# A change to a kernel

A Trainium2 kernel in raw Bass. Each change is traced through the code before it is run; then its result is given, and at the end why.

## The inputs

From the reference program:

~~~python
kernel_name = 'mk_recurrent_d1_jaxref_r4_f56dfe'
_drawn_inputs = setup_inputs
def setup_inputs(seed: int=0):
    np.random.seed(seed)
    _w = jnp.asarray
    def _L0_attn_setup():
        import jax, jax.numpy as jnp
        import numpy as np
        HEADS = 16
        key = jax.random.key(seed)
        ks = jax.random.split(key, 5)
        B, T, D = (2, 512, 512)
        s = 0.02
        return {'x': jax.random.normal(ks[0], (B, T, D), dtype=jnp.float32), 'Wq': jax.random.normal(ks[1], (D, D), dtype=jnp.float32) * s, 'Wk': jax.random.normal(ks[2], (D, D), dtype=jnp.float32) * s, 'Wv': jax.random.normal(ks[3], (D, D), dtype=jnp.float32) * s, 'Wo': jax.random.normal(ks[4], (D, D), dtype=jnp.float32) * s}
    _L0_attn_in = _L0_attn_setup()
    def _L0_ffn_setup():
        import jax, jax.numpy as jnp
        import numpy as np
        LN_EPS = 1e-05
        Q_EPS = 1e-05
        def ternary_quantize(w):
            scale = jnp.mean(jnp.abs(w))
            return jnp.clip(jnp.round(w / (scale + Q_EPS)), -1.0, 1.0)
        def layernorm(x, gamma, beta):
            mu = jnp.mean(x, axis=-1, keepdims=True)
            var = jnp.mean(jnp.square(x - mu), axis=-1, keepdims=True)
            return (x - mu) * jax.lax.rsqrt(var + LN_EPS) * gamma + beta
        key = jax.random.key(seed)
        k_x, k_w = jax.random.split(key)
        B, S, D_IN, D_OUT = (4, 512, 512, 512)
        x = jax.random.normal(k_x, (B, S, D_IN), dtype=jnp.float32)
        std = np.sqrt(2.0 / D_OUT).astype(np.float32)
        weight = jax.random.normal(k_w, (D_OUT, D_IN), dtype=jnp.float32) * std
        bias = jnp.zeros((D_OUT,), dtype=jnp.float32)
        ln_gamma = jnp.ones((D_IN,), dtype=jnp.float32)
        ln_beta = jnp.zeros((D_IN,), dtype=jnp.float32)
        return {'x': x, 'weight': weight, 'bias': bias, 'ln_gamma': ln_gamma, 'ln_beta': ln_beta}
    _L0_ffn_in = _L0_ffn_setup()
    _d = {'L0_attn_x': _L0_attn_in['x'], 'L0_attn_Wq': _L0_attn_in['Wq'], 'L0_attn_Wk': _L0_attn_in['Wk'], 'L0_attn_Wv': _L0_attn_in['Wv'], 'L0_attn_Wo': _L0_attn_in['Wo'], 'L0_ffn_weight': _L0_ffn_in['weight'], 'L0_ffn_bias': _L0_ffn_in['bias'], 'L0_ffn_ln_gamma': _L0_ffn_in['ln_gamma'], 'L0_ffn_ln_beta': _L0_ffn_in['ln_beta']}
    _x0 = _d['L0_attn_x']
    _d['L0_attn_x'] = jax.random.normal(jax.random.fold_in(jax.random.key(seed), 1), (2, 2048, 512), dtype=_x0.dtype)
    del _x0
    return _d
def setup_inputs(seed=0):
    import zlib
    import numpy as np
    out = dict(_drawn_inputs(seed))
    spreads = {'L0_ffn_bias': (0.0, 0.8), 'L0_ffn_ln_gamma': (1.0, 0.6), 'L0_ffn_ln_beta': (0.0, 0.8)}
    factors = {'L0_attn_Wq': 8.0, 'L0_attn_Wk': 8.0}
    for name, (base, spread) in spreads.items():
        noise = np.random.default_rng([zlib.crc32(name.encode()), seed]).standard_normal(out[name].shape)
        drawn = base * np.exp(spread * noise) if base else spread * noise
        out[name] = jnp.asarray(drawn.astype(out[name].dtype))
    for name, factor in factors.items():
        out[name] = (out[name] * factor).astype(out[name].dtype)
    return out
~~~

## The kernel

This version passes the check below. Parts that the changes do not touch are left out, as marked.

~~~python
from contextlib import ExitStack
import concourse.bass as bass
from concourse import mybir
F32 = mybir.dt.float32
F32R = mybir.dt.float32r
BF16 = mybir.dt.bfloat16
F16 = mybir.dt.float16
ACT = mybir.ActivationFunctionType
ALU = mybir.AluOpType
AX = mybir.AxisListType
P = 128
B, T, D, H = 2, 2048, 512, 16
DH = D // H
KT = D // P
HQ = P // DH
NQ = H // HQ
NQUAD = B * NQ
CW = 512
NCH = T // CW
CT = CW // P
NT = T // P
SCALE = float(T) ** -0.5
# ... lines 23 to 26 left out
NSTEP = sum(CT * c + CT for c in range(NCH))
STEPS = [(c, j) for c in range(NCH) for j in range(CT * c + CT)]
NPAIR = HQ // 2
START = 8
GROUPS = STEPS[::2]
NG = len(GROUPS)
FIRST = [GROUPS.index((c, 0)) for c in range(NCH)]
# ... lines 34 to 38 left out
def max_banks():
    banks = []
    for h in range(HQ):
        for i in range(NT):
            for f in range((i + 1) // CT):
                banks.append(([(h, i, f * CW, CW)], slice(h, h + 1), slice(i * MXC + f, i * MXC + f + 1)))
    for i in range(NT):
        w = (i + 1) % CT * P
        if w:
            slot = i * MXC + (i + 1) // CT
            heads = max(1, CW // w)
            for h in range(0, HQ, heads):
                banks.append(([(h + x, i, (i + 1) // CT * CW, w) for x in range(heads)], slice(h, h + heads), slice(slot, slot + 1)))
    return banks
def diagonal(seg):
    h, tile, k0, w = seg
    return k0 + w == (tile + 1) * P
def quarter_of(bank):
    return bank[0][0][1] // CT
MAXB = sorted(max_banks(), key=quarter_of)
NMB = len(MAXB)
ENDS = [sum(quarter_of(bank) <= q for bank in MAXB) for q in range(NCH)]
NLOW = ENDS[1]
def width(s):
    c, j = STEPS[s]
    return CW - max(0, j - CT * c) * P
def on_diagonal(s):
    c, j = STEPS[s]
    return j >= CT * c
def diagonals_before(s):
    return sum(on_diagonal(i) for i in range(s))
def summed(gr, last):
    c, j = GROUPS[gr]
    return not (last and c > 0 and j >= CT * c)
def summed_before(gr, last):
    return sum(summed(g, last) for g in range(gr))
# ... lines 75 to 84 stand in the diff
        order.append(("bank", q, k))
        if k + 1 in ENDS:
            due.append((len(order) + TURN_LAG, q, ENDS.index(k + 1)))
        if due and len(order) >= due[0][0]:
            order.append(("turn", *due.pop(0)[1:]))
    return order + [("turn", *d[1:]) for d in due]
def max_entries():
    early = max_order([(0, k) for k in range(NLOW)])
    pieces = [(0, 0, FIRST_STEPS, [(0, k) for k in range(NLOW, ENDS[2])]), (0, FIRST_STEPS, OWN_STEPS, [(0, k) for k in range(ENDS[2], NMB)])]
    for qn in range(NQUAD):
        if qn:
            pieces.append((qn, 0, OWN_STEPS, [(qn, k) for k in range(UPFRONT, NMB)]))
        pieces.append((qn, OWN_STEPS, NSTEP, [(qn + 1, k) for k in range(UPFRONT) if qn + 1 < NQUAD]))
    order = max_order([bank for piece in pieces for bank in piece[3]])
    shares, start = {}, 0
    for z, (qn, first, end, banks) in enumerate(pieces):
        upto = order.index(("bank", *banks[-1])) + 1 if banks else len(order)
# ... lines 102 to 111 stand in the diff
    return early + order, len(early), shares
ENTRIES, NEARLY, SHARES = max_entries()
def max_bank(n):
    return 1 + n % 2 if n < NEARLY else n % NBS
def used_before(n):
    held = [m for m in range(max(0, n - 2 * NBS), n) if max_bank(m) == max_bank(n)]
    return held[-1] if held else None
def banks_upto(n):
    return sum(e[0] == "bank" for e in ENTRIES[:n + 1])
def turns_upto(n):
    return sum(e[0] == "turn" for e in ENTRIES[:n + 1])
# ... lines 123 to 135 left out
def build(nc, x, Wq, Wk, Wv, Wo, Wf, bias, gamma, beta, out):
    top = ExitStack()
    with top:
# ... lines 139 to 144 left out
        q_hi = nc.dram_tensor("q_hi", [B * D, T], F32).ap()
        q_lo = nc.dram_tensor("q_lo", [B * D, T], F32).ap()
        k_hi = nc.dram_tensor("k_hi", [B * D, T], F32).ap()
        k_lo = nc.dram_tensor("k_lo", [B * D, T], F32).ap()
        v_quad = nc.dram_tensor("v_quad", [NQUAD * P, NT * P], F32).ap()
        v_cum = nc.dram_tensor("v_cum", [B * D, T], F32).ap()
        m_rows = nc.dram_tensor("m_rows", [NQUAD * NCH * HQ, CW], F32).ap()
        gate = nc.dram_tensor("gate", [B * T, D], F32).ap()
        num_t = nc.dram_tensor("num_t", [B * D, T], F32).ap()
        l_rows = nc.dram_tensor("l_rows", [B * H, T], F32).ap()
        r_rows = nc.dram_tensor("r_rows", [B * H, T], F32).ap()
# ... lines 156 to 161 left out
        ahead = sbuf(pa, "ahead", [P, 2 * P + 1], F32)
# ... lines 163 to 168 left out
        xh.append(sbuf(pa, "xh1", [P, KT, CW], F32R))
        xl.append(sbuf(pa, "xl1", [P, KT, CW], F32R))
# ... lines 171 to 197 left out
        acc = [[sbuf(pc, f"acc{i}_{p}", [P, 2, CW], F32) for p in range(NPAIR)] for i in range(2)]
        cum = [sbuf(pc, f"cum{i}", [P, CW], F32) for i in range(2)]
        E = [sbuf(pc, f"E{i}", [P, CW], F32) for i in range(2)]
        later = sbuf(pc, "later", [P, CW], F16)
        tot = sbuf(pc, "tot", [P, 1], F32)
        halves = [sbuf(pc, f"half{i}", [P, HQ, T // 2], F32R) for i in range(2)]
        Vs = [sbuf(pc, f"Vs{i}", [P, NT, P], F32) for i in range(2)]
        halves += [sbuf(pc, f"half{i}", [P, HQ, T // 2], F32R) for i in range(2, 8)]
# ... lines 206 to 218 left out
        gr = [sbuf(pd, f"gr{i}", [P, CT, D], F32) for i in range(2)]
# ... lines 220 to 222 left out
        lr = sbuf(pd, "lr", [P, H * T // P], F32)
# ... lines 224 to 227 left out
        at_half.append(sbuf(pd, "at_values", [P, 15 * 2 * P], F32))
# ... lines 229 to 232 left out
        at_half.append(sbuf(pd, "at_other", [P, 9 * 2 * P], F32))
# ... lines 234 to 253 left out
        P_full = sem("P_full")
# ... lines 255 to 260 left out
        xl_done = sem("xl_done")
# ... lines 262 to 265 left out
        yh_done = sem("yh_done")
# ... lines 267 to 270 left out
        vs_done = sem("vs_done")
# ... lines 272 to 284 left out
        cum_in = [sem(f"cum_in{i}") for i in range(2)]
        tot_in = sem("tot_in")
# ... lines 287 to 292 left out
        e_in = [sem(f"e_in{i}") for i in range(2)]
        S_full = sem("S_full")
        exp_done = sem("exp_done")
        pool_waited = sem("pool_waited")
# ... lines 297 to 300 left out
        later_done = sem("later_done")
        sum_done = sem("sum_done")
        L_full = sem("L_full")
        E_done = sem("E_done")
        sub_done = sem("sub_done")
        SE_done = sem("SE_done")
        NE_done = sem("NE_done")
# ... lines 308 to 331 left out
        AT_GATE, AT_KEYS, AT_VALUES, NPU = NQ, NQ + CT, 2 * NQ + CT, 2 * NQ + 2 * CT
        NCHUNK = B * NCH
        last_step = [STEPS.index((c, CT * c + CT - 1)) for c in range(NCH)]
        credited = [mrow_done, P_full, yl_done, V_full, vs_out, gs_done, cs_done, zb_done, carry_done, ost_done, lst_done, L_full, pv_done, sum_done, sel_done, later_done, SE_done, NE_done, exp_done, mx_done, sub_done, oo_done, sg_done, E_done,
                    *st_out, *gs_out, *cs_out, *ost_out, *lst_out, *oo_out, mul_done, al_done, D_full]
        block = top.enter_context(nc.Block())
        def phase_a_over(eng):
            for s in range(4):
                eng.wait_ge(st_out[s], START + NCHUNK * 2 * 32)
            eng.wait_ge(vs_out, START + NCHUNK * NQ * 16)
            for m in range(NQ):
                eng.wait_ge(cs_out[m], START + NCHUNK * 16)
            for s in range(2):
                eng.wait_ge(gs_out[s], START + NCHUNK * (CT // 2) * 16)
            eng.wait_ge(carry_done, START + NCHUNK * NQ)
            eng.wait_ge(T_full, KT + NCHUNK * KT)
            eng.wait_ge(V_full, START + NCHUNK * NQ)
            eng.wait_ge(P_full, START + NCHUNK * NPU)
        def attention_over(eng):
            for s in range(2):
                eng.wait_ge(ost_out[s], START + NQUAD * NCH // 2 * 16)
                eng.wait_ge(lst_out[s], START + NQUAD * NCH // 2 * 16)
            eng.wait_ge(L_full, START + NQUAD * NCH)
            eng.wait_ge(NE_done, START + NQUAD * NCH)
            eng.wait_ge(ost_done, START + NQUAD * NCH)
        def quads(body):
            for qn in range(NQUAD):
                body(qn, qn % 2, qn < NQUAD - 1, qn > 0)
        def numerators(b, c):
            return num_t[bass.ds(b * D, D), c * CW:(c + 1) * CW].rearrange("(k p) w -> p k w", p=P)
        all_banks = [bank[:] for bank in psM] + [bank[:] for bank in psS]
        WIDE = STEPS.index((3, 0)) * HQ
        def score_bank(n, last):
            return all_banks[(n - WIDE) % len(all_banks)] if last and n >= WIDE else psS[n % NBS][:]
        def weights(s, h):
            c, j = STEPS[s]
# ... lines 368 to 376 left out
        def chunks(body):
            for n in range(NCHUNK):
                body(n, n % NCH, n + 1 < NCHUNK)
        @block.sync
        def _(sp):
# ... lines 382 to 389 left out
            sp.dma_start(bias_b[:], bias.rearrange("(u n) -> u n", u=1).broadcast_to([P, D])).then_inc(bias_in, 16)
# ... lines 391 to 396 left out
            def load_half(qn, par, half):
                cols = slice(half * T // 2, (half + 1) * T // 2)
                def heads(a):
                    return a[bass.ds(qn * P, P), cols].rearrange("(h d) t -> d h t", d=DH)
                into = (kq_low, kq_high)[half][par]
                for g, (qa, ka) in enumerate(((q_hi, k_hi), (q_lo, k_hi), (q_hi, k_lo))):
                    rows = slice(g * DH, (g + 1) * DH)
                    sp.dma_start(Qs[par][half][rows].bitcast(F32), heads(qa)).then_inc(into, 16)
                    sp.dma_start(Ks[par][half][rows].bitcast(F32), heads(ka)).then_inc(into, 16)
            def load_ones(par, half):
                sp.dma_start(Ks[par][half][MROW:MROW + 1].bitcast(F32).rearrange("o h t -> o (h t)"),
                             ones[0:HQ * T // 2 // P, :]).then_inc(ones_in[par][half], 16)
            def load_values(qn, par):
                sp.dma_start(Vs[par][:], v_quad[bass.ds(qn * P, P), :].rearrange("p (j n) -> p j n", n=P)).then_inc(v_in[par], 16)
# ... lines 411 to 417 left out
            def load_chunk(m, c):
                i, cols = c % 2, slice(c * CW, (c + 1) * CW)
                sp.wait_ge(ost_out[i], START + (m * (NCH // 2) + c // 2) * 16)
                sp.dma_start(cum[i][:], v_cum[bass.ds(m * P, P), cols]).then_inc(cum_in[i], 16)
                if c == 0:
                    sp.wait_ge(sub_done, START + m * NCH)
                    sp.dma_start(tot[:], v_cum[bass.ds(m * P, P), T - 1:T],
                                 allow_slow_non_contiguous=True).then_inc(tot_in, 16)
                sp.wait_ge(lst_out[i], START + (m * (NCH // 2) + c // 2) * 16)
                sp.wait_ge(m0_out[c], (m + 1) * 16)
                for h in range(HQ):
                    sp.dma_start(E[i][h * DH:(h + 1) * DH, :],
                                 m_rows[bass.ds((NCH * m + c) * HQ + h, 1), :].broadcast_to([DH, CW])).then_inc(e_in[i], 16)
            def chunk(n, c, ahead):
# ... lines 432 to 437 left out
                    sp.wait_ge(lo_done, n * 2 * NQ + k + 1)
                    sp.dma_start(lo[rows, cols], st_lo[k % 4][:].bitcast(F32)).then_inc(st_out[k % 4], 16)
                for k in range(NQ):
                    store_parts(k)
                if n + 2 < NCHUNK:
                    load_x(n + 2)
# ... lines 444 to 449 stand in the diff
                    for k in range(4):
                        sp.wait_ge(st_out[k], START + 2 * 2 * 32)
                    sp.wait_ge(whi_done, 3)
                    sp.wait_ge(wlo_done, 3)
                    load_half(0, 0, 0)
                    load_ones(0, 0)
                if n == NCHUNK - 3:
# ... lines 457 to 467 stand in the diff
                    sp.dma_start(v_quad[bass.ds(b * D + m * P, P), cols].rearrange("p (j n) -> p j n", n=P),
                                 vs[:, :, m * P:(m + 1) * P]).then_inc(vs_out, 16)
                for m in range(NQ):
                    sp.wait_ge(cs_done, START + n * NQ + m + 1)
                    sp.dma_start(v_cum[bass.ds(b * D + m * P, P), cols], cs[m][:]).then_inc(cs_out[m], 16)
            chunks(chunk)
            phase_a_over(sp)
            def store_chunk(qn, c):
                i, cols = c % 2, slice(c * CW, (c + 1) * CW)
                sp.wait_ge(ost_done, START + qn * NCH + c + 1).then_inc(sp_waited, 1)
                sp.dma_start(num_t[bass.ds(qn * P, P), cols], cum[i][:]).then_inc(ost_out[i], 16)
                sp.wait_ge(lst_done, START + qn * NCH + c + 1).then_inc(sp_waited, 1)
                sp.dma_start(l_rows[bass.ds(qn * HQ, HQ), cols], E[i][::DH, :]).then_inc(lst_out[i], 16)
            for half in range(2):
                load_half(1, 1, half)
                load_ones(1, half)
            load_values(1, 1)
            def denominators(b):
                sp.dma_start(lr[:], l_rows[bass.ds(b * H, H), :].rearrange("r (a w) -> (r a) w", w=H * T // P)).then_inc(lr_in, 16)
            def reciprocals(b):
                sp.wait_ge(lrec_done, b + 1)
                sp.dma_start(r_rows[bass.ds(b * H, H), :].rearrange("r (a w) -> (r a) w", w=H * T // P), lr[:]).then_inc(r_out, 16)
                sp.wait_ge(r_out, (b + 1) * 16)
            def spread(b, c):
                for k in range(KT):
                    for h in range(HQ):
                        sp.dma_start(rb[c][h * DH:(h + 1) * DH, k, :],
                                     r_rows[bass.ds(b * H + k * HQ + h, 1), c * CW:(c + 1) * CW].broadcast_to([DH, CW])).then_inc(r_in[c], 16)
            def quad(qn, par, more, follows):
                if not more:
                    sp.wait_ge(pv_done, START + (NQUAD - 1) * NSTEP)
# ... lines 499 to 502 left out
                if follows:
                    store_chunk(qn - 1, NCH - 1)
                    load_chunk(qn, 1)
                    if more:
                        sp.wait_ge(pv_done, START + qn * NSTEP)
                        load_half(qn + 1, 1 - par, 1)
                        load_values(qn + 1, 1 - par)
                store_chunk(qn, 0)
# ... lines 511 to 517 stand in the diff
                store_chunk(qn, 1)
                store_maxima(qn, 3)
# ... lines 520 to 532 stand in the diff
                    sp.wait_ge(pv_done, START + qn * NSTEP + STEPS.index((NCH - 1, NT // 2)))
                    load_half(qn + 2, par, 0)
            quads(quad)
            store_chunk(NQUAD - 1, NCH - 1)
            attention_over(sp)
            sp.dma_start(ac[2][:], numerators(0, 2)).then_inc(ac_in[2], 16)
            spread(0, 2)
            def batch(b, more):
                if more:
                    denominators(b + 1)
                for c in range(NCH):
                    n = b * NCH + c
                    if c == 0:
                        sp.wait_ge(mul_done, START + n * KT)
                        spread(b, NCH - 1)
                        if more:
                            reciprocals(b + 1)
                    if more and c < NCH - 1:
                        sp.wait_ge(mul_done, START + (n + 1) * KT)
                        spread(b + 1, c)
# ... lines 553 to 555 left out
            for s in range(2):
                sp.wait_ge(oo_out[s], START + NCHUNK // 2 * 16)
        @block.gpsimd
        def _(pool):
# ... lines 560 to 564 left out
            g.affine_select(out=ident[:], in_=ones[:], compare_op=ALU.is_equal, fill=0.0, base=0,
                            pattern=[[1, P]], channel_multiplier=-1).then_inc(const_a, 1)
            pool.wait_ge(const_a, 4)
            def powers(n):
                for i, to in enumerate((rstd, r2[n % 2])):
                    pool.wait_ge(ve_done, 2 * n + i + 1)
                    g.tensor_tensor(to[:], ve[i][:], mhalf[:], ALU.pow).then_inc(rstd_done, 1)
# ... lines 572 to 585 left out
            g.affine_select(out=negm[:], in_=negm[:], compare_op=ALU.is_ge, fill=-BIG, base=CW - P,
                            pattern=[[-1, CW]], channel_multiplier=1).then_inc(const_c, 1)
            pool.wait_ge(const_c, 3)
            masks_none = mx[:].rearrange("p (h t) c -> p h t c", h=HQ)[:, :, NT - 1, CT]
            g.affine_select(out=masks_none, in_=masks_none, compare_op=ALU.is_gt, fill=-BIG, base=P - 1,
                            pattern=[[0, HQ]], channel_multiplier=-1).then_inc(const_c, 1)
            for n in range(2, NCHUNK):
                powers(n)
            def quad(qn, par, more, follows):
                exps = qn * NSTEP * HQ
                def select(s):
                    c, j = STEPS[s]
                    o = (j - CT * c) * P
                    for p in range(NPAIR):
                        pool.wait_ge(exp_done, START + exps + s * HQ + 2 * p + 2).then_inc(pool_waited, 1)
                        tile = (Pb[s % RING][:, 2 * p:2 * p + 2] if j else acc[c % 2][p])[:, :, o:o + P]
                        g.affine_select(out=tile, in_=tile, compare_op=ALU.is_ge, fill=0.0, base=0,
                                        pattern=[[0, 2], [1, P]], channel_multiplier=-1).then_inc(sel_done, 1)
                def add(gr):
                    c, j = GROUPS[gr]
                    s = 2 * gr + 1
                    o = max(0, j + 1 - CT * c) * P
                    if j == 0:
                        pool.wait_ge(pv_done, START + qn * NSTEP + s)
                    for p in range(NPAIR):
                        heads, to = slice(2 * p, 2 * p + 2), acc[c % 2][p]
                        if on_diagonal(s):
                            pool.wait_ge(sel_done, START + (qn * NDIAG + diagonals_before(s)) * NPAIR + p + 1).then_inc(pool_waited, 1)
                        else:
                            pool.wait_ge(exp_done, START + exps + s * HQ + 2 * p + 2)
# ... lines 616 to 621 stand in the diff
                        select(s)
                        select(s + 1)
                        if j > CT * c and summed(gr, not more):
                            add(gr - 1)
# ... lines 626 to 642 stand in the diff
                    pool.wait_ge(ac_in[c], (b + 1) * 16)
                    pool.wait_ge(r_in[c], (b + 1) * H * 16)
                    for k in range(KT):
                        g.tensor_tensor(ac[c][:, k, :], ac[c][:, k, :], rb[c][:, k, :], ALU.mult).then_inc(mul_done, 1)
        @block.scalar
        def _(act):
            a = nc.scalar
# ... lines 650 to 655 left out
            def y_high(m, k):
                a.activation(yh[:, k, :], turn_bank(m, k)[:], ACT.Identity, bias=zeros[:, 0:1], scale=gam[:, k:k + 1]).then_inc(yh_done, 1)
# ... lines 658 to 662 left out
            for k in range(KT):
                act.wait_ge(xl_done, k + 1)
# ... lines 665 to 667 left out
            for k in range(KT):
                a.activation(xh[1][:, k, 0:P], zeros[:, 0:P], ACT.Identity, bias=bet[:, k:k + 1], scale=1.0).then_inc(bet_done, 1)
# ... lines 670 to 681 left out
            def chunk(n, c, ahead):
                def high(k):
                    act.wait_ge(P_full, START + n * NPU + (k if k < NQ else AT_KEYS + k - NQ) + 1)
# ... lines 685 to 694 left out
                for k in range(KT):
                    high(NQ + k)
                    max_rows(early_share(n, early_slot("keys", k)))
                    if ahead:
# ... lines 699 to 702 left out
                for j in range(CT):
                    act.wait_ge(P_full, START + n * NPU + AT_VALUES + j + 1)
                    a.copy(vs[:, j, :], psP[j % 4][:]).then_inc(vs_done, 1)
            chunks(chunk)
            def exps(qn, s, last=False):
                c, j = STEPS[s]
# ... lines 709 to 711 left out
                else:
                    act.wait_ge(pv_done, START + qn * NSTEP + s - RING + 1)
                    if s % 2:
                        act.wait_ge(sum_done, START + (qn * NG + summed_before(max(0, s // 2 - 1), last) - (s < 2)) * NPAIR)
                for h in range(HQ):
                    act.wait_ge(S_full, (qn * NSTEP + s) * HQ + h + 1)
                    a.activation(weights(s, h)[:, o:], score_bank(s * HQ + h, last)[:, o:], ACT.Exp, scale=SCALE).then_inc(exp_done, 1)
# ... lines 719 to 735 stand in the diff
                        exps(qn + 1, 0)
            quads(quad)
            def high(n, c):
                act.wait_ge(D_full, START + (n - 1) * CT)
                for k in range(KT):
                    act.wait_ge(mul_done, START + n * KT + k + 1)
                    a.copy(ah[c % 2][:, k, :], ac[c][:, k, :]).then_inc(ah_done, 1)
            def load_xg(n, c):
                act.dma_start(xr[c % 2][:], x_v[n]).then_inc(xg_in[c % 2], 16)
                act.dma_start(gr[c % 2][:], gate_v[n]).then_inc(xg_in[c % 2], 16)
# ... lines 746 to 748 left out
            def batch(b, more):
                for c in range(NCH):
                    n = b * NCH + c
                    follows = more or c < NCH - 1
# ... lines 753 to 757 left out
                    if more and c < NCH - 1:
# ... lines 759 to 765 left out
        def _(dve):
# ... lines 767 to 777 left out
            def normal(n):
# ... lines 779 to 781 left out
                for j in range(CT):
                    ins = v.tensor_scalar(xn[:, j, :], xt[:, j, :], mv[:, j, 0:1], rstd[:, j:j + 1], ALU.subtract, ALU.mult)
                ins.then_inc(xt_used, 1)
                v.tensor_tensor(vr[:], mv[:, :, 1], rstd[:], ALU.mult).then_inc(vr_done, 1)
                dve.wait_ge(vr_done, 2 * n + 1)
                v.tensor_tensor(vr[:], vr[:], rstd[:], ALU.mult).then_inc(vr_done, 1)
                dve.wait_ge(vr_done, 2 * n + 2)
                v.tensor_scalar(ve[1][:], vr[:], EPS, None, ALU.add).then_inc(ve_done, 1)
            def x_low(m, k):
                dve.wait_ge(yh_done if m else xh_done, m * KT + k + 1)
                v.tensor_tensor(xl[m % 2][:, k, :], turn_bank(m, k)[:], xh[m % 2][:, k, :].bitcast(F32), ALU.subtract).then_inc(xl_done, 1)
            def y_low(m, k):
                dve.wait_ge(yh_done, m * KT + k + 1)
                v.scalar_tensor_tensor(out=yl[:, k, :], in0=turn_bank(m, k)[:], scalar=gam[:, k:k + 1], in1=yh[:, k, :].bitcast(F32),
                                       op0=ALU.mult, op1=ALU.subtract).then_inc(yl_done, 1)
# ... lines 797 to 805 left out
            v.tensor_scalar(wsc[:, 0:1], psW[:, 0:1], 1.0 / (D * D), EPS, ALU.mult, ALU.add).then_inc(wprep, 1)
            dve.wait_ge(wprep, 1)
            v.tensor_scalar(wsc[:, 1:2], wsc[:, 0:1], 0.5, None, ALU.mult).then_inc(wprep, 1)
            v.tensor_scalar(wsc[:, 2:3], wsc[:, 0:1], -0.5, None, ALU.mult).then_inc(wprep, 1)
# ... lines 810 to 816 left out
            for k in range(KT):
                dve.wait_ge(bet_done, k + 1)
                v.scalar_tensor_tensor(out=xl[1][:, k, 0:P], in0=ones[:], scalar=bet[:, k:k + 1], in1=xh[1][:, k, 0:P].bitcast(F32),
                                       op0=ALU.mult, op1=ALU.subtract).then_inc(betl_done, 1)
            def maxima(entries):
                flat = mx[:].rearrange("p (h t) c -> p h (t c)", h=HQ)
                for n in entries:
                    kind, m, *rest = ENTRIES[n]
                    if kind == "bank":
                        segs, heads, slots = MAXB[rest[0]]
                        w, ns, nh = segs[0][3], len(segs), heads.stop - heads.start
                        dve.wait_ge(M_full, n + 1)
                        bank = all_banks[max_bank(n)]
                        if diagonal(segs[0]):
                            for z, (h, tile, k0, _) in enumerate(segs):
                                part = bank[:, z * w:(z + 1) * w]
                                slot = tile * MXC + k0 // CW
                                ins = v.tensor_tensor_reduce(out=part, in0=part, in1=negm[:, CW - w:], scale=1.0, scalar=-3e38,
                                                             op0=ALU.add, op1=ALU.max, accum_out=flat[:, h, slot:slot + 1])
                        else:
                            ins = v.tensor_reduce(flat[:, heads, slots], bank[:, 0:ns * w].rearrange("p (a b c) -> p a b c", a=nh, c=w),
# ... lines 838 to 841 left out
            def row_maxima(m, c):
                dve.wait_ge(mx_done, START + m * NMB + ENDS[c])
# ... lines 844 to 847 left out
            def chunk(n, c, ahead):
                def low(k):
                    dve.wait_ge(hi_done, n * 2 * NQ + k + 1)
                    v.tensor_tensor(st_lo[k % 4][:], psP[k % 4][:], st_hi[k % 4][:].bitcast(F32), ALU.subtract).then_inc(lo_done, 1)
                if n == EARLY_CHUNKS[0]:
                    dve.wait_ge(const_c, FOR_MAXIMA)
# ... lines 854 to 859 stand in the diff
                low(2)
                maxima(early_share(n, early_slot("queries", 2)))
                low(3)
                maxima(early_share(n, early_slot("queries", 3)))
                if n == 0:
                    dve.wait_ge(B_full, 1)
# ... lines 866 to 868 left out
                for j in range(CT):
                    dve.wait_ge(P_full, START + n * NPU + AT_GATE + j + 1)
                    dve.wait_ge(gs_done, START + n * CT + max(0, j - 1))
                    v.scalar_tensor_tensor(out=zb[j % 2][:], in0=psP[j % 4][:], scalar=r2[n % 2][:, j:j + 1], in1=bias_b[:],
                                           op0=ALU.mult, op1=ALU.add).then_inc(zb_done, 1)
                    maxima(early_share(n, early_slot("gate", j)))
                for k in range(KT):
                    low(NQ + k)
                    maxima(early_share(n, early_slot("keys", k)))
# ... lines 878 to 883 stand in the diff
                    dve.wait_ge(carry_done, START + n * NQ)
                    v.tensor_tensor_scan(cs[m][:], psT[m][:], zeros[:], 0.0 if c == 0 else carry[:, m:m + 1],
                                         ALU.add, ALU.add).then_inc(cs_done, 1)
                for m in range(NQ):
# ... lines 888 to 893 stand in the diff
            def numerators(qn, c):
                i, k = c % 2, qn * NCH + c
                dve.wait_ge(pv_done, START + qn * NSTEP + last_step[c] + 1)
                dve.wait_ge(SE_done, START + k + 1)
                v.tensor_tensor(cum[i][:], psO[:], cum[i][:], ALU.add).then_inc(ost_done, 1)
            def denominators(qn, c):
                i, k = c % 2, qn * NCH + c
                dve.wait_ge(L_full, START + k + 1)
                dve.wait_ge(NE_done, START + k + 1)
                v.tensor_tensor(E[i][:], psL[:], E[i][:], ALU.add).then_inc(lst_done, 1)
            def quad(qn, par, more, follows):
                for gr, (c, j) in enumerate(GROUPS):
                    if j == 0 and (c > 0 or follows):
                        numerators(*((qn, c - 1) if c else (qn - 1, NCH - 1)))
                    for s in (2 * gr, 2 * gr + 1):
                        for h in range(HQ):
# ... lines 910 to 916 stand in the diff
                            dve.wait_ge(wo_done, 1)
                            v.tensor_tensor(wo_l[:], wo_s[:], wo_h[:].bitcast(F32), ALU.subtract).then_inc(wo_done, 1)
                if not more:
                    numerators(qn, NCH - 1)
                    denominators(qn, NCH - 1)
            quads(quad)
# ... lines 923 to 927 left out
            def batch(b, more):
                for c in range(NCH):
                    n = b * NCH + c
                    if more or c < NCH - 1:
                        low(n + 1, (c + 1) % NCH)
                    if more and c == 0:
                        reciprocals(b + 1)
                    dve.wait_ge(xg_in[c % 2], (b * 2 + c // 2 + 1) * 32)
                    dve.wait_ge(oo_out[c % 2], START + (b * 2 + c // 2) * 16)
                    for j in range(CT):
                        dve.wait_ge(D_full, START + n * CT + j + 1)
                        v.tensor_tensor(sg[j % 2][:], psD[4 * (c % 2) + j][:], gr[c % 2][:, j, :], ALU.mult).then_inc(sg_done, 1)
# ... lines 940 to 943 left out
        def _(pe):
            t = nc.tensor
            pe.wait_ge(const_a, 4)
            def transposes(bank, src, at, full):
                for j in range(CT):
                    ins = t.transpose(bank[:, j * P:(j + 1) * P], src[:, j, at * P:(at + 1) * P], ident[:])
# ... lines 950 to 974 left out
            def max_scores(entries):
                for n in entries:
                    kind, m, *rest = ENTRIES[n]
                    bank, before = all_banks[max_bank(n)], used_before(n)
                    if before is not None and ENTRIES[before][0] == "bank":
# ... lines 980 to 982 left out
                    if kind == "turn":
                        c = rest[0]
                        pe.wait_ge(mtop_done, 2 * (NCH * m + c + 1)).then_inc(pe_waited, 1)
                        t.transpose(bank[0:2 * HQ * CT, 0:P], mtop[:, c, :], ident[:]).then_inc(M_full, 1)
                        continue
                    Q, K, (segs, _, _) = Qs[m % 2], Ks[m % 2], MAXB[rest[0]]
# ... lines 989 to 992 left out
                    for z, (h, tile, k0, w) in enumerate(segs):
                        half = k0 // (T // 2)
                        ins = t.matmul(bank[:, z * w:(z + 1) * w], Q[tile // HALF][0:STACK, h, tile % HALF * P:(tile % HALF + 1) * P],
                                       K[half][0:STACK, h, k0 - half * T // 2:k0 - half * T // 2 + w],
                                       start=(z == 0), stop=(z == len(segs) - 1), skip_group_check=True)
# ... lines 998 to 1004 left out
            def chunk(n, c, ahead):
                X, XL = xh[n % 2], xl[n % 2]
                def product(bank, parts, weights=None):
                    for a, (left, right) in enumerate(parts):
                        if n == 0 and weights is not None and a != 1:
                            pe.wait_ge((whi_done, None, wlo_done)[a], weights + 1)
                        for k in range(KT):
                            ins = t.matmul(psP[bank][:], left(k), right(k), start=(a + k == 0),
                                           stop=(a == len(parts) - 1 and k == KT - 1))
                    ins.then_inc(P_full, 1)
                def part(src, cols=slice(None)):
                    return lambda k: src[:, k, cols]
                for m in range(NQ):
                    cols = slice(m * P, (m + 1) * P)
                    pe.wait_ge(vs_done, (n - 1) * CT + m + 1) if n else pe.wait_ge(xl_done, KT)
                    if n == 0 and m == NQ - 1:
# ... lines 1021 to 1026 stand in the diff
                for j in range(CT):
                    pe.wait_ge(lo_done, n * 2 * NQ + j + 1)
                    cols = slice(j * P, (j + 1) * P)
                    product(j, [(part(yh, cols), part(wf_t)), (part(yl, cols), part(wf_t))])
                    early(n, early_slot("gate", j))
                for m in range(NQ):
                    pe.wait_ge(zb_done, START + n * CT + m + 1)
                    cols = slice(m * P, (m + 1) * P)
                    product(m, [(part(w_hi[1], cols), part(X)), (part(w_hi[1], cols), part(XL)), (part(w_lo[1], cols), part(X))], 1)
                    early(n, early_slot("keys", m))
                    if ahead:
                        turn_x(n + 1, m)
                for j in range(CT):
# ... lines 1040 to 1045 stand in the diff
                        pe.wait_ge(yl_done, START + min(n + 2, NCHUNK) * KT - 1 + m)
                    elif n:
                        pe.wait_ge(cs_done, START + (n - 1) * NQ + m + 1)
                        taken = [e for e in range(min((n - EARLY_CHUNKS[0] + 1) * EARLY_SHARE, NEARLY))] if n in EARLY_CHUNKS else []
                        if taken:
                            pe.wait_ge(mx_done, START + banks_upto(taken[-1]))
                            pe.wait_ge(mrow_done, START + turns_upto(taken[-1]))
                    else:
# ... lines 1054 to 1059 stand in the diff
                o = max(0, j - CT * c) * P
                n = s * HQ + h
                if j == 0 and h == 0:
                    pe.wait_ge(mrow_in[c], (qn + 1) * HQ * 16)
                    if qn < 2 and c % 2 == 0:
                        pe.wait_ge(ones_in[qn][c // 2], 16)
                        pe.wait_ge((kq_low, kq_high)[c // 2][qn], 96)
                if last and WIDE <= n < WIDE + NBS:
                    pe.wait_ge(mrow_done, START + 4 * NQUAD)
                elif last and n >= WIDE:
                    pe.wait_ge(exp_done, START + qn * NSTEP * HQ + n - len(all_banks) + 1)
                elif n >= NBS:
                    pe.wait_ge(exp_done, START + qn * NSTEP * HQ + n - NBS + 1)
                elif qn > 0:
                    pe.wait_ge(exp_done, START + qn * NSTEP * HQ)
                t.matmul(score_bank(n, last)[:, o:], Ks[par][j // HALF][0:MROW + 1, h, j % HALF * P:(j % HALF + 1) * P],
                         Qs[par][c // 2][0:MROW + 1, h, c % 2 * CW + o:(c % 2 + 1) * CW], start=True, stop=True).then_inc(S_full, 1)
            for h in range(HQ):
                scores(0, 0, 0, h)
            def quad(qn, par, more, follows):
                V = Vs[par]
                def values(s):
                    c, j = STEPS[s]
# ... lines 1083 to 1087 left out
                    for h in range(HQ):
# ... lines 1089 to 1091 left out
                        else:
                            pe.wait_ge(exp_done, START + (qn * NSTEP + s) * HQ + h + 1)
# ... lines 1094 to 1096 left out
                    if j > 0 and j % 2 == 0 or not summed(s // 2, not more):
# ... lines 1098 to 1103 left out
                def row_sums(qn, c, final):
                    last = FIRST[c + 1] if c + 1 < NCH else NG
# ... lines 1106 to 1110 left out
                def run(s, ahead, slots):
                    for h in range(HQ):
                        if ahead:
                            scores(*ahead, s, h, not more)
# ... lines 1115 to 1117 left out
                if qn == 0:
                    pe.wait_ge(cs_done, START + NCHUNK * NQ)
                def ahead(s):
                    if s + 2 < NSTEP:
                        run(s + 2, (qn, par), s)
                    elif s + 2 > NSTEP and more:
# ... lines 1124 to 1126 left out
                for gr, (c, j) in enumerate(GROUPS):
                    s = 2 * gr
                    ahead(s)
                    if on_diagonal(s):
                        ahead(s + 1)
                    values(s)
                    if j == 0 and (c > 0 or follows):
                        row_sums(*((qn, c - 1, not more) if c else (qn - 1, NCH - 1, False)))
                    if not on_diagonal(s):
                        ahead(s + 1)
                    values(s + 1)
                if not more:
                    row_sums(qn, NCH - 1, True)
            quads(quad)
            pe.wait_ge(ost_done, START + NQUAD * NCH)
            pe.wait_ge(lst_done, START + NQUAD * NCH)
# ... lines 1143 to 1163 left out
def kernel(**inputs):
# ... lines 1165 to 1169 left out
    for name in _INS:
        a = np.ascontiguousarray(inputs[name])
        arrays[f"in_{name}"] = a
        args.append(nc.dram_tensor(f"in_{name}", a.shape, mybir.dt.from_np(a.dtype), kind="ExternalInput").ap())
    out = nc.dram_tensor("out_0", (B, T, D), F32, kind="ExternalOutput").ap()
# ... lines 1175 to 1177 left out
~~~

## The check

Each version is built for the chip and then run in the instruction-level simulator with its race detector on. The run must end, and the outputs must be finite and agree with the reference within bounds. A version can fail by a data race, a semaphore race, a deadlock, NaN or inf, wrong values, a read of memory that it has not written, or a refusal by the build. The simulator fills memory that was never written with NaN and refuses most reads of bytes that still belong to an earlier tile.

## Change 1, to the kernel above

~~~diff
--- before.py
+++ after.py
@@ -75,10 +75,25 @@
 OWN_STEPS = 19
 FIRST_STEPS = 8
 TURN_LAG = 4
-def step_time(s):
-    return width(s) + P
-OWN = NMB * sum(step_time(s) for s in range(OWN_STEPS)) // sum(step_time(s) for s in range(NSTEP))
-UPFRONT = NMB - OWN
+def step_room(s):
+    c, j = STEPS[s]
+    ahead = STEPS[(s + 2) % NSTEP]
+    scores = 1.1 + 4.4 * (CW - max(0, ahead[1] - CT * ahead[0]) * P) / CW
+    section = width(s) / CW * (2 if j and j % 2 == 0 else 1)
+    return scores / 2.5 + section - (1 if j == 0 else 0)
+def bank_cost(bank):
+    segs = bank[0]
+    if diagonal(segs[0]):
+        return sum(0.15 + 0.47 * w / CW for _, _, _, w in segs)
+    return 0.7
+COSTS = [bank_cost(bank) for bank in MAXB]
+ROOM = [step_room(s) for s in range(NSTEP)]
+UPFRONT = min(k for k in range(NMB) if sum(COSTS[k:]) * sum(ROOM) <= sum(COSTS) * sum(ROOM[:OWN_STEPS]))
+def masked_keys(qn, gr):
+    found = [(qn, c) for c in range(NCH) if gr == FIRST[c] + (c > 0) and (c or qn == 0)]
+    if gr == FIRST[NCH - 1] + 4 and qn + 1 < NQUAD:
+        found.append((qn + 1, 0))
+    return found
 def max_order(banks):
     order, due = [], []
     for q, k in banks:
@@ -102,10 +117,16 @@
         if z == len(pieces) - 1:
             first, end = first, first + 2
         steps = [(s, h) for s in range(first, end) for h in range(HQ)]
-        whole, past, k = sum(step_time(s) for s, _ in steps), 0, start
+        costs = [COSTS[e[2]] if e[0] == "bank" else 0.4 for e in order[start:upto]]
+        whole, cost, past, spent, k = sum(ROOM[s] for s, _ in steps), sum(costs), 0, 0, start
         for s, h in steps:
-            past += step_time(s)
-            to = start + (upto - start) * past // whole
+            past += ROOM[s]
+            to = k
+            while to < upto and (spent + costs[to - start] / 2) * whole < cost * past:
+                spent += costs[to - start]
+                to += 1
+            if (s, h) == steps[-1]:
+                to = upto
             shares[qn, s, h] = range(len(early) + k, len(early) + to)
             k = to
         start = upto
@@ -444,6 +465,12 @@
                 for j in range(CT):
                     sp.wait_ge(gs_done, START + n * CT + j + 1)
                     sp.dma_start(gate_t[n * CT + j], gs[j % 2][:]).then_inc(gs_out[j % 2], 16)
+                if n == NCHUNK - 1:
+                    sp.wait_ge(P_full, START + n * NPU + AT_GATE + CT)
+                    load_half(0, 0, 1)
+                    load_ones(0, 1)
+                    load_chunk(0, 0)
+                    load_values(0, 0)
                 for k in range(NQ, 2 * NQ):
                     store_parts(k)
                 if n == EARLY_CHUNKS[0] - 1:
@@ -457,11 +484,6 @@
                     store_maxima(0, 0)
                 if n == NCHUNK - 1:
                     store_maxima(0, 1)
-                    sp.wait_ge(P_full, START + n * NPU + AT_GATE + CT)
-                    load_chunk(0, 0)
-                    load_values(0, 0)
-                    load_half(0, 0, 1)
-                    load_ones(0, 1)
                     load_chunk(0, 1)
                 sp.wait_ge(vs_done, (n + 1) * CT)
                 for m in range(NQ):
@@ -511,7 +533,6 @@
                 store_maxima(qn, 2)
                 load_chunk(qn, 2)
                 if not more:
-                    reciprocals(0)
                     for i in range(2):
                         sp.wait_ge(ost_out[i], START + NQ * NCH // 2 * 16)
                         sp.dma_start(ac[i][:], numerators(0, i)).then_inc(ac_in[i], 16)
@@ -520,13 +541,13 @@
                 load_chunk(qn, 3)
                 if more:
                     store_maxima(qn + 1, 0)
-                else:
-                    spread(0, 0)
                 store_chunk(qn, 2)
                 if more:
                     load_chunk(qn + 1, 0)
                     store_maxima(qn + 1, 1)
                 else:
+                    reciprocals(0)
+                    spread(0, 0)
                     sp.wait_ge(wo_done, 2)
                     spread(0, 1)
                 if qn + 2 < NQUAD:
@@ -616,6 +637,17 @@
                         if j > 0:
                             pool.wait_ge(sum_done, START + (qn * NG + summed_before(gr, not more)) * NPAIR + p - 1)
                         g.tensor_tensor(to[:, :, o:], to[:, :, o:], Pb[s % RING][:, heads, o:], ALU.add).then_inc(sum_done, 1)
+                def later_keys(qn, c):
+                    i, k = c % 2, qn * NCH + c
+                    pool.wait_ge(NE_done, START + k).then_inc(pool_waited, 1)
+                    g.iota(later[:], pattern=[[-1, CW]], base=T - 1 - c * CW, channel_multiplier=0,
+                           allow_small_or_imprecise_dtypes=True).then_inc(later_done, 1)
+                    pool.wait_ge(sub_done, START + k + 1)
+                    pool.wait_ge(E_done, START + k + 1)
+                    g.tensor_tensor(cum[i][:], cum[i][:], E[i][:], ALU.mult).then_inc(SE_done, 1)
+                    pool.wait_ge(SE_done, START + k + 1)
+                    pool.wait_ge(later_done, START + k + 1)
+                    g.tensor_tensor(E[i][:], later[:], E[i][:], ALU.mult).then_inc(NE_done, 1)
                 for gr, (c, j) in enumerate(GROUPS):
                     s = 2 * gr
                     if on_diagonal(s):
@@ -626,17 +658,8 @@
                             add(gr)
                     else:
                         add(gr)
-                    if gr == FIRST[c] + (c > 0):
-                        i, k = c % 2, qn * NCH + c
-                        pool.wait_ge(NE_done, START + k).then_inc(pool_waited, 1)
-                        g.iota(later[:], pattern=[[-1, CW]], base=T - 1 - c * CW, channel_multiplier=0,
-                               allow_small_or_imprecise_dtypes=True).then_inc(later_done, 1)
-                        pool.wait_ge(sub_done, START + k + 1)
-                        pool.wait_ge(E_done, START + k + 1)
-                        g.tensor_tensor(cum[i][:], cum[i][:], E[i][:], ALU.mult).then_inc(SE_done, 1)
-                        pool.wait_ge(SE_done, START + k + 1)
-                        pool.wait_ge(later_done, START + k + 1)
-                        g.tensor_tensor(E[i][:], later[:], E[i][:], ALU.mult).then_inc(NE_done, 1)
+                    for masked in masked_keys(qn, gr):
+                        later_keys(*masked)
             quads(quad)
             with pool.Fori(0, B) as b:
                 for c in range(NCH):
@@ -719,17 +742,19 @@
                     if s >= 2:
                         max_rows(max_share(qn, s - 2, h))
             exps(0, 0)
+            def exp_masked(qn, c):
+                i = c % 2
+                act.wait_ge(e_in[i], (qn * (NCH // 2) + c // 2 + 1) * HQ * 16)
+                a.activation(E[i][:], E[i][:], ACT.Exp, scale=SCALE).then_inc(E_done, 1)
+                act.wait_ge(cum_in[i], (qn * (NCH // 2) + c // 2 + 1) * 16)
+                if c == 0:
+                    act.wait_ge(tot_in, (qn + 1) * 16)
+                a.activation(cum[i][:], cum[i][:], ACT.Identity, bias=tot[:, 0:1], scale=-1.0).then_inc(sub_done, 1)
             def quad(qn, par, more, follows):
                 for gr, (c, j) in enumerate(GROUPS):
                     exps(qn, 2 * gr + 1, not more)
-                    if gr == FIRST[c] + (c > 0):
-                        i = c % 2
-                        act.wait_ge(e_in[i], (qn * (NCH // 2) + c // 2 + 1) * HQ * 16)
-                        a.activation(E[i][:], E[i][:], ACT.Exp, scale=SCALE).then_inc(E_done, 1)
-                        act.wait_ge(cum_in[i], (qn * (NCH // 2) + c // 2 + 1) * 16)
-                        if c == 0:
-                            act.wait_ge(tot_in, (qn + 1) * 16)
-                        a.activation(cum[i][:], cum[i][:], ACT.Identity, bias=tot[:, 0:1], scale=-1.0).then_inc(sub_done, 1)
+                    for masked in masked_keys(qn, gr):
+                        exp_masked(*masked)
                     if gr + 1 < NG:
                         exps(qn, 2 * gr + 2, not more)
                     elif more:
@@ -854,6 +879,8 @@
                 if ahead:
                     moments(n + 1)
                 low(0)
+                if n:
+                    sums(n - 1)
                 low(1)
                 if ahead:
                     normal(n + 1)
@@ -878,6 +905,8 @@
                     if ahead:
                         x_low(n + 1, k)
                         y_low(n + 1, k)
+            def sums(n):
+                c = n % NCH
                 for m in range(NQ):
                     dve.wait_ge(V_full, START + n * NQ + m + 1)
                     dve.wait_ge(cs_out[m], START + n * 16)
@@ -888,6 +917,7 @@
                     dve.wait_ge(cs_done, START + n * NQ + m + 1)
                     v.tensor_copy(carry[:, m:m + 1], cs[m][:, CW - 1:CW]).then_inc(carry_done, 1)
             chunks(chunk)
+            sums(NCHUNK - 1)
             def reciprocals(b):
                 dve.wait_ge(lr_in, (b + 1) * 16)
                 v.reciprocal(lr[:], lr[:]).then_inc(lrec_done, 1)
@@ -910,7 +940,7 @@
                             maxima(max_share(qn, s, h))
                     if j == 0 and (c > 0 or follows):
                         denominators(*((qn, c - 1) if c else (qn - 1, NCH - 1)))
-                        if c == 1 and not more:
+                        if c == NCH - 1 and not more:
                             reciprocals(0)
                             dve.wait_ge(wo_in, 16)
                             v.tensor_copy(wo_h[:], wo_s[:]).then_inc(wo_done, 1)
@@ -1021,6 +1051,8 @@
                         pe.wait_ge(wprep, 1)
                     product(m, [(part(w_hi[0], cols), part(X)), (part(w_hi[0], cols), part(XL)), (part(w_lo[0], cols), part(X))], 0)
                     early(n, early_slot("queries", m))
+                    if n and m == 0:
+                        turn_values(n - 1)
                 if n == 0:
                     gate_weights()
                 pe.wait_ge(yl_done, START + (n + 1) * KT)
@@ -1040,6 +1072,7 @@
                     pe.wait_ge(lo_done, n * 2 * NQ + NQ + j + 1)
                     cols = slice(j * P, (j + 1) * P)
                     product(j, [(part(X, cols), part(w_hi[2])), (part(XL, cols), part(w_hi[2])), (part(X, cols), part(w_lo[2]))], 2)
+            def turn_values(n):
                 pe.wait_ge(vs_done, (n + 1) * CT)
                 for m in range(NQ):
                     if m < 2:
@@ -1054,6 +1087,7 @@
                         pe.wait_ge(bias_done, 1)
                     transposes(psT[m], vs, m, V_full)
             chunks(chunk)
+            turn_values(NCHUNK - 1)
             pe.wait_ge(vs_done, NCHUNK * CT)
             def scores(qn, par, s, h, last=False):
                 c, j = STEPS[s]
~~~

### Trace

1. The hunks in order.
- Planning code: `step_time` and `OWN` go. `ROOM`, `COSTS`, a new `UPFRONT` and `masked_keys` arrive.
- `max_entries`: slots are now filled by cost.
- SP chunk 7: `load_half(0, 0, 1)`, `load_ones(0, 1)`, `load_chunk(0, 0)` and `load_values(0, 0)` move before the key stores and `store_maxima(0, 1)`.
- SP last quad: `reciprocals(0)` and `spread(0, 0)` move later.
- Pool and ACT: work on cum, E, tot and later for (qn+1, 0) moves to group FIRST[3]+4 of quad qn.
- DVE: `sums(n - 1)` runs in chunk n after `low(0)`, and `sums(7)` after the loop. `reciprocals(0)` moves from c==1 to c==3.
- PE: `turn_values(n - 1)` runs in chunk n after query product 0, and the last call follows the loop. It touches psT, vs and V_full.

2. Counts for the plan. NSTEP = 4+8+12+16 = 40 and NG = 20, with FIRST = [0, 2, 6, 12]. Banks per quarter are 11, 27, 43 and 59, so NMB = 140 and ENDS = [11, 38, 81, 140]. Costs per quarter are 7.1, 18.3, 29.5 and 40.7, in all 95.6. ROOM sums to about 56.0 for steps 0..18 and 65.5 for 19..39. The tail may cost 44.05. Quarter 3 takes 40.7, the last four banks of quarter 2 take 2.01, and one more takes 0.77; the next 0.77 does not fit. So UPFRONT = 76 (the old formula gives 74). It still lies in quarter 2, and the list slices remain legal.

3. Does slot filling lose or repeat an entry? `to` starts at `k`, advances only below `upto`, and is forced to `upto` on the last slot. `costs[to - start]` stays inside `order[start:upto]`. The ranges are contiguous, as before.

4. Is each turn early enough? Turn (qn, 3) follows four banks in the piece from step 19, so it falls near steps 19 to 20. PE needs it for `scores` of step 24, issued in `ahead(22)`. ACT handles slot s-2, so slot 20 is reached in exps 22, whose scores were issued in `ahead(20)`. For the last quad, `first + 2` gives steps 19 and 20. The single turn costs 0.4 and is placed once past exceeds half of 24.3. After step 19 past is 11.04 and at (20, 0) it is 14.36, so the slot is (20, 0), in time. Turn (0, 2) follows four banks of the piece from step 8. At about 0.975 per slot it falls at (8, 3); exps 10 reaches it before `ahead(10)` needs step 12. No cycle arises.

5. Does `exp_masked(qn + 1, 0)` at group 16 wait for something ACT itself does later? It waits `e_in[0]`, so SP must pass `store_maxima(qn + 1, 0)`, `store_chunk(qn, 2)` and `load_chunk(qn + 1, 0)`. Turn (qn+1, 0) stands after 15 banks and one turn, about 10.3 of 53.3 in cost, hence near step 23. ACT has done slots up to 31 after exps 33. Chunk 2 results come from DVE at group 12. `sub_done` at START + (qn+1)*4 comes from `exp_masked(qn, 3)` at group 13. The chain runs backwards in time only.

6. Are cum[0], E[0] and tot free there? `load_chunk` waits `ost_out[0]` and `lst_out[0]` at START + (qn+1)*2*16, which covers the stores of chunks 0 and 2. tot also waits for all four subtractions. The full multiple of 16 means that the data has moved. Pool waits `sub_done` and `E_done` at k+1 with k = (qn+1)*4, and `NE_done` at k comes from its own (qn, 3) at group 13. `masked_keys` yields (0, 0), (0, 1), (0, 2), (0, 3), (1, 0), (1, 1) and so on, each once and in order, on both engines. Both new positions use existing operand kinds on SBUF.

7. Does the delayed `sums` deadlock? In chunk n, DVE needs V_full START + n*NQ. PE gives it in `turn_values(n - 1)` after query product 0 of chunk n, which waits `vs_done` from chunk n-1. The m < 2 branch waits `yl_done` at START + (n+1)*KT - 1 + m, reached by `y_low(n, k)` in DVE chunk n-1. SP at the end of chunk n-1 waits for `cs_done`, which needs `low(0)` of chunk n. That needs the query product and ACT `high(0)`, and the st stores it depends on are issued earlier. x(n+1), which `moments(n + 1)` needs, was issued by `load_x` in SP chunk n-1 before that wait. The loop closes.

8. Could vs be overwritten before its transposes? ACT writes vs in chunk n only after P_full for AT_VALUES of chunk n. PE issues that product after the transposes, and the Trainium skill page on TensorE says matmuls complete in program order. For chunk 7 nobody rewrites vs in the loop.

9. psT against the early maxima. `taken` covers entries of chunks up to n-1 when called as `turn_values(n - 1)`. PE has already called `early(n, early_slot("queries", 0))`. Are those entries uncovered? In DVE chunk n the printed lines run `low(0)`, `sums`, `low(1)`, `normal`, `low(2)`, and only then `maxima(... ("queries", 2))`. Slots 0 and 1 have no DVE consumer, so a passing kernel must have them empty. The first new early entry therefore comes after `turn_values`. Its guard against the DVE scan of psT is in left-out lines; a `cs_done` count for chunk n-1 there is still satisfiable after m = 2. An unconditional wait at slot 0 would hang, but no printed line shows one. turn_x's wait is also left out; the relative order of `turn_values(n - 1)` and `turn_x(n + 1)` is unchanged.

10. carry and cs. `sums(n)` waits `carry_done` START + n*NQ, `cs_out[m]` START + n*16 and V_full. These values depend only on its own n and its sequence is intact. The local `c = n % NCH` is defined anew.

11. SP chunk 7 loads. DRAM sources: quad 0 reads batch 0, chunks 0 to 3. tot reads the cum store of chunk 3, and SP has seen `cs_done` of chunk 6, which followed a DVE wait on `cs_out` through chunk 5. v_quad and q/k stores are similarly old through st and vs reuse (the exact waits are partly left out). `m0_out[0]` comes from `store_maxima(0, 0)` in chunk 5, so `load_chunk(0, 0)` does not wait on a later store. SBUF destinations: the wait on the gate products is kept and `gs_done` of all four precedes. What used to hold in addition was the key `lo_done`. If a destination overlapped key weights this would race; the layout is left out.

12. Last quad: DVE reaches `reciprocals(0)` at group 12 after `denominators(7, 2)`. SP calls `reciprocals(0)` after `store_chunk(7, 2)`, which needs exactly that. `wo_done` 2 follows on DVE. `lr_in` was loaded by SP at the quad's start, in left-out lines. `spread(0, 0)` still follows `r_out`.

13. Forecast: no printed line leads to a failure. The riskiest new access is PE writing psT[2] and psT[3] in chunk n beside the early maxima; `pe.wait_ge(mx_done, START + banks_upto(taken[-1]))` closes it while slots 0 and 1 are empty. Residual risk is a race from the earlier chunk 7 loads, then a hang in a left-out wait. A pass is expected.

Verdict before the run: it passes the check (chance of passing: 77 in 100).

### Result

The version failed with a data race.

~~~text
RaceCondition: Single-core race (core 0)
READ(xl1) without proper synchronization with prior op WRITE(xl1) which is DVE instruction #76, but this READ is only synchronized with DVE instructions through #75.
Prior Instruction I-7261 : DVE TensorTensor wait:S[yh_done]>=8 out=[dt.float32r@xl1_set+1536:[[2048, 128], [1, 512]]] in=[dt.float32@psT1_set:[[512, 128], [1, 512]], dt.float32@xh1_set+1536:[[2048, 128], [1, 512]]] op=AluOpType.subtract  update:S[xl_done]++1
Current Instruction I-11115 :  PE Matmult out=[dt.float32@psP0_set:[[512, 128], [1, 512]]] in=[dt.float32r@xl1_set+1536:[[2048, 128], [1, 512]], dt.float32r@w_hi0_set+1536:[[2048, 128], [1, 128]]] start_tensor_calc=False stop_tensor_calc=False tile_size=(128, 128) tile_position=(0, 0) 
~~~

## Trying a fix

The message pairs DVE's write of `xl1+1536` (prior I-7261, DVE #76) with PE's read of it (current I-11115). Its wait, `yh_done>=8`, fits only `x_low(1, 3)`. The reader is chunk 1's query product 0, part `XL`, k=3. PE's printed wait there, `vs_done` >= 1, follows ACT, not this DVE write. Before the change, the value transposes ended chunk 0 and waited `yl_done` >= START + 7, then START + 8; the latter is `y_low(1, 3)`, issued after `x_low(1, 3)`. Moving them into `turn_values(n - 1)`, after product 0, removed that order. A repair must order `x_low(n, 3)` before product 0 in every chunk. `xl_done` >= (n + 1) * KT counts exactly those writes and equals the existing wait at n=0. Later products inherit it; gate products keep their own `yl_done` wait.

~~~diff
--- before.py
+++ after.py
@@ -1047,5 +1047,8 @@
                 for m in range(NQ):
                     cols = slice(m * P, (m + 1) * P)
-                    pe.wait_ge(vs_done, (n - 1) * CT + m + 1) if n else pe.wait_ge(xl_done, KT)
+                    if m == 0:
+                        pe.wait_ge(xl_done, (n + 1) * KT)
+                    if n:
+                        pe.wait_ge(vs_done, (n - 1) * CT + m + 1)
                     if n == 0 and m == NQ - 1:
                         pe.wait_ge(wprep, 1)
~~~

The wait covers all four `x_low` writes before any query product reads `XL`. DVE issues them in chunk n-1, from turns that PE has already issued, and before `sums(n - 1)`, so no cycle appears. Later `xl_done` increments come from DVE in order after the counted ones. The residual risk is a second fault hidden behind chunk 1, likely around the early maxima's banks beside the delayed `sums`, or in the earlier chunk 7 loads, whose layout is left out. Chance of passing: 77 in 100.

The patched version passed the check.

The run confirms that the missing order sat before the query products; the patched version was not run on a chip. The patch cures the fault with the exact count and gives up no part of the change. One reading is false: "fits only `x_low(1, 3)`". `y_low(1, 3)` also waits `yh_done` >= 8; the `xl1` output and the subtract settle it. The forecast's early-maxima and layout worries were guesses at left-out lines, and no fault showed there.

## Why change 1 failed

The Trainium skill's architecture page gives the rule: engines run in parallel and meet only through semaphores. In DVE `chunk(0)` the last key trip runs `low(NQ + 3)`, then `x_low(1, 3)`. The last value product of PE `chunk(0)` waits `lo_done` 8, which is `low(NQ + 3)`, likely #75, one instruction short.

Before the change, `turn_values`' code at the end of `chunk(0)` closed that gap. A chip has the same unordered read and could multiply stale `xl1`, though intervening matmuls may often hide it (not run).

The trace in hindsight. Step 7 went wrong. It quotes "`yl_done` at START + (n+1)*KT - 1 + m" and places `turn_values(n - 1)` "after query product 0", but asks only whether the wait can be met. It assumed that the moved wait guarded nothing between its old place and its new one.

The printed code shows otherwise: `X, XL = xh[n % 2], xl[n % 2]`, with `part(XL)` in the first query product. Step 8 checked the reuse of `vs` and step 9 that of psT, but no step visited the reads of `xl` by the product that overtook the wait. Step 13's "no printed line leads to a failure" is therefore false, and its riskiest access was the wrong one. The recount of the bank plan in step 2 (11, 27, 43, 59; 140) holds.

To carry over. When a block with waits is moved later on an engine, list each instruction it now follows and check that each one's reads and writes are still ordered behind the earlier conflicting accesses to the same bytes (in PSUM, between engines, to the same bank and quadrant) by something other than the moved waits, as well as whether the moved waits can be met.
